# A change to a kernel

A Trainium2 kernel in raw Bass. Each change is traced through the code before it is run; then its result is given, and at the end why.

## The inputs

The reference program's inputs, by name, type and shape:

~~~text
x: float32 [16, 256, 128]
ctx_1024: float32 [16, 64, 128]
mask_BxS2_bf0: bool [16, 64]
mask_BxS2_bk0: bool [16, 64]
g_xattn: float32 [2]
g_ffn: float32 [2]
L0_xattn_Wq: float32 [128, 128]
L0_xattn_bq: float32 [128]
L0_xattn_Wk: float32 [128, 128]
L0_xattn_bk: float32 [128]
L0_xattn_Wv: float32 [128, 128]
L0_xattn_bv: float32 [128]
L0_xattn_Wo: float32 [128, 128]
L0_xattn_bo: float32 [128]
L0_ffn_router_w: float32 [128, 4]
L0_ffn_router_b: float32 [4]
L0_ffn_w1: float32 [4, 128, 512]
L0_ffn_w3: float32 [4, 128, 512]
L0_ffn_w2: float32 [4, 512, 128]
L1_xattn_ln_x_w: float32 [128]
L1_xattn_ln_x_b: float32 [128]
L1_xattn_ln_l_w: float32 [128]
L1_xattn_ln_l_b: float32 [128]
L1_xattn_Wq: float32 [128, 512]
L1_xattn_Wkv: float32 [128, 1024]
L1_xattn_q_scale: float32 [64]
L1_xattn_k_scale: float32 [64]
L1_xattn_Wo: float32 [512, 128]
L1_xattn_ln_o_w: float32 [128]
L1_xattn_ln_o_b: float32 [128]
L1_ffn_Wg: float32 [8, 128]
L1_ffn_routing_bias: float32 [8]
L1_ffn_W1: float32 [8, 341, 128]
L1_ffn_W2: float32 [8, 341, 128]
L1_ffn_W3: float32 [8, 128, 341]
L1_ffn_Ws1: float32 [341, 128]
L1_ffn_Ws2: float32 [341, 128]
L1_ffn_Ws3: float32 [128, 341]
~~~

## The kernel

This version passes the check below. Parts that the changes do not touch are left out, as marked.

~~~python
from contextlib import ExitStack
import concourse.bass as bass
import numpy as np
from concourse import mybir
F32 = mybir.dt.float32
F32R = mybir.dt.float32r
I32 = mybir.dt.int32
U8 = mybir.dt.uint8
ACT = mybir.ActivationFunctionType
ALU = mybir.AluOpType
AX = mybir.AxisListType
P = 128
NB, NT, NCTX = 16, 256, 64
# ... lines 14 to 17 left out
H1, C1 = 8, 64
# ... lines 19 to 21 left out
NEG = -float(np.finfo(np.float32).max)
# ... lines 23 to 33 left out
        self.sem, self.base, self.k, self.round, self.per = sem, 0, 0, 0, 0
    def start(self, i, per):
        self.round, self.per, self.k = i, per, 0
    def value(self):
        return self.round * self.per + (self.base + self.k)
    def end_body(self):
        assert self.k == self.per, (self.k, self.per)
    def end(self, rounds):
        self.base += rounds * self.per
        self.round, self.per, self.k = 0, 0, 0
# ... lines 44 to 52 left out
    scale = np.float32(C0 ** -0.5)
    rope = np.concatenate([cos[:, :NCTX], sin[:, :NCTX], cos[:, QPOS:] * scale, sin[:, QPOS:] * scale], 1)
    eye = np.eye(P, dtype=np.float32)
# ... lines 56 to 86 left out
    chunks = lambda w: w.reshape(w.shape[0], -1, P, P).transpose(2, 0, 1, 3).reshape(P, -1)
# ... lines 88 to 105 left out
def ffn_plan(layer):
    if layer == 0:
        n, f, chunks = E0, F0, 4
    else:
        n, f, chunks = E1 + 1, F1, 3
# ... lines 111 to 113 left out
    def __init__(self, layer, before=None, jobs=0):
        self.plan = ffn_plan(layer)
        self.units, self.experts, self.chunks = len(self.plan), self.plan[-1][0] + 1, self.plan[-1][1] + 1
# ... lines 117 to 127 left out
WA_COLS = 3 * H1 * C1
# ... lines 129 to 132 left out
        for at in range(0, cols, STAGE):
            jobs.append((src, at, dst, at, min(STAGE, cols - at)))
    return jobs
def build(nc, ins, out, stop="D"):
    ctx = ExitStack()
    JOBS = split_jobs()
# ... lines 139 to 142 left out
    with ctx:
        def sb(name, shape, dt=F32, scope=ctx):
            return scope.enter_context(nc.sbuf_tensor(name, shape, dt))
        def sem(name):
# ... lines 147 to 149 left out
        wa_hi, wa_lo = sb("wa_hi", [P, WA_COLS], F32R), sb("wa_lo", [P, WA_COLS], F32R)
# ... lines 151 to 159 left out
        kmask = sb("kmask", [P, NB, NCTX], U8)
        tg = sb("tg", [P, 4])
        stat = sb("stat", [P, 4, 6])
        mv = sb("mv", [P, 4, 2])
# ... lines 164 to 168 left out
        def col(name):
            k = COLS.index(name)
            return cols[:, k:k + 1]
# ... lines 172 to 174 left out
        eye = C("eye")
        bank = [ctx.enter_context(nc.psum_tensor(f"bank{i}", [P, 512], F32)) for i in range(8)]
# ... lines 177 to 214 left out
        cmp_gt = sb("cmp_gt", [P, 4, E1 * E1], scope=scope_f)
        cmp_eq = sb("cmp_eq", [P, 4, E1 * E1], scope=scope_f)
        g2 = sb("g2", [P, 4, 2 * E1], F32R, scope=scope_f)
        gT = sb("gT", [2 * E1, 2, BLK], F32R, scope=scope_f)
        scope_f.close()
# ... lines 220 to 234 stand in the diff
        qcT = sb("qcT", [P, 4, NT], scope=scope_c)
        kcT = sb("kcT", [P, 4, KEYS], scope=scope_c)
        sc = sb("sc", [P, 2, 4, KEYS], scope=scope_c)
        rs_qk = sb("rs_qk", [P, 3, 48], scope=scope_c)
        on1 = sb("on1", [P, 2, 2, P], scope=scope_c)
        smx = sb("smx", [P, 4, 4], scope=scope_c)
        smx2 = sb("smx2", [P, 4, 4], scope=scope_c)
        pcT = sb("pcT", [P, 3, 512], scope=scope_c)
        ocT = sb("ocT", [P, 4, NT], scope=scope_c)
        yn = sb("yn", [P, 2, P], scope=scope_c)
        qks = sb("qks", [P, 1], scope=scope_c)
        lno = sb("lno", [P, 2, P], scope=scope_c)
        scope_c.close()
        x_loaded, small_loaded = sem("x_loaded"), sem("small_loaded")
        staged = [sem("staged_0"), sem("staged_1")]
        split, split_hi = sem("split"), sem("split_hi")
        sel_ready = sem("sel_ready")
        rw_ready = sem("rw_ready")
        gate_ready = sem("gate_ready")
        stored = sem("stored")
        dve_own = Chain(sem("dve_own"))
        a_k, a_kdone, a_ctxdup, a_xq, a_t, a_xqT, a_qv, a_q, a_v, a_kb, a_s, a_sm, a_exp, a_pt, a_pT, a_pv, a_on, \
            a_ot, a_oT, a_y, a_x = (sem(n) for n in (
# ... lines 258 to 260 left out
        f_xn, f_t, f_xhi, f_xlo, f_lg, f_lgd, f_ex, f_g2, f_gt, f_gT = (sem(n) for n in (
            "f_xn", "f_x_turned", "f_x_hi", "f_x_lo", "f_logits", "f_logits_read", "f_gate_exp", "f_gate", "f_gate_turned", "f_gT"))
        f_up, f_silu, f_h, f_hi, f_lo, f_down, f_y, f_G, f_gbc, f_yg, f_acc, f_at, f_x = (sem(n) for n in (
            "f_up", "f_silu", "f_h", "f_h_hi", "f_h_lo", "f_down", "f_y", "f_gate_spread", "f_gate_bc", "f_yg",
            "f_acc", "f_acc_turned", "f_x"))
        ctx_loaded = sem("ctx_loaded")
        c_cn, c_ct, c_c32, c_chi, c_clo, c_setup = (sem(n) for n in (
            "c_ctx_rows", "c_ctx_turned", "c_ctx32", "c_ctx_hi", "c_ctx_lo", "c_setup"))
        c_xn, c_t, c_lat32, c_hi, c_lo, c_proj, c_qk, c_sq, c_ss, c_v, c_kn, c_qt, c_tev = (sem(n) for n in (
            "c_rows", "c_turned", "c_lat32", "c_kv_hi", "c_kv_lo", "c_projected", "c_qk_read", "c_squares", "c_sums",
            "c_values_read", "c_keys_normed", "c_qk_turned", "c_qk_turned_read"))
        c_s, c_sm, c_nb, c_exp, c_pt, c_pT0, c_pT1, c_pT2, c_pv, c_oT, c_y, c_yd, c_x, c_rq, c_on, c_ot = (sem(n) for n in (
# ... lines 273 to 278 stand in the diff
            a, y, s = buf[:, 0, 0:n], buf[:, 1, 0:n], buf[:, 2, 0:n]
            def link(ins):
                dve_own.k += 1
                ins.then_inc(dve_own.sem, 1)
                dve.wait_ge(dve_own.sem, dve_own.value())
            if least is None:
                link(dve.tensor_scalar(a, v, mul, add, ALU.mult, ALU.add))
# ... lines 286 to 294 left out
        RSQRT_STEPS = 12
        def linker(dve):
            def link(ins):
                dve_own.k += 1
                ins.then_inc(dve_own.sem, 1)
                dve.wait_ge(dve_own.sem, dve_own.value())
# ... lines 301 to 303 left out
        def _(sp):
# ... lines 305 to 309 left out
            for n, (src, at, _, _, width) in enumerate(JOBS[:JOBS_C] if stop < "C" else JOBS):
                if n == JOBS_C:
                    sp.wait_ge(f_x, NBLK)
                    sp.dma_start(ctxr[:, :, :], ins["ctx"].rearrange("(t p) d -> p t d", p=P)).then_inc(ctx_loaded, 16)
                if n >= 2:
                    sp.wait_ge(split, n - 1)
                sp.dma_start(stage[:, n % 2, 0:width], ins[src][:, at:at + width]).then_inc(staged[n % 2], 16)
# ... lines 317 to 328 left out
        def _(pool):
            def split_job(n):
                src, at, dst, to, width = JOBS[n]
                hi, lo = {"w": (w_hi, w_lo), "wa": (wa_hi, wa_lo)}[dst]
                st = stage[:, n % 2, 0:width]
                pool.wait_ge(staged[n % 2], 16 * (n // 2 + 1))
                pool.tensor_scalar(hi[:, to:to + width], st, 1.0, None, ALU.mult).then_inc(split_hi, 1)
# ... lines 336 to 361 left out
        def _(pe):
# ... lines 363 to 422 left out
            def ffn(L):
# ... lines 424 to 470 left out
                def spread(n, e, k):
# ... lines 472 to 475 left out
                    at = (L.sel0 + e - L.gated0) * P
                    pe.matmul(bank[6][:, :], sel[0:2 * E, at:at + P], gT[0:2 * E, k, :], start=True,
                              stop=True).then_inc(f_G, 1)
                def one_block(i, k, more):
# ... lines 480 to 497 left out
                    if k == 1:
                        for u in (U - 2, U - 1):
                            down(blk * U + u, u, 1, blk * X + L.plan[u][0])
                        acc_turn(blk, 1, blk + 2 if more else blk + 1)
# ... lines 502 to 504 left out
                pe.wait_ge(split, L.jobs)
                with pe.Fori(0, NBLK // 2 - 1) as i:
                    one_block(i, 0, True)
                    one_block(i, 1, True)
                one_block(NBLK // 2 - 1, 0, True)
# ... lines 510 to 575 stand in the diff
                for it in range(4):
                    h = 2 * g + it // 2
# ... lines 578 to 592 stand in the diff
            def c_out(n):
                pe.wait_ge(c_oT, 4 * n + 4)
                for t in range(2):
                    for g in range(4):
# ... lines 597 to 640 stand in the diff
            def pass_c():
                for half in range(2):
                    pe.wait_ge(c_cn, half + 1)
                    for t in range(4):
                        mm = pe.transpose(bank[half][:, t * P:(t + 1) * P], ctxr[:, 4 * half + t, :], eye)
                    mm.then_inc(c_ct, 1)
# ... lines 647 to 664 stand in the diff
            if stop >= "C":
                pass_c()
            if stop >= "D":
                ffn(L1)
        @block.scalar
        def _(act):
            act.wait_ge(small_loaded, SMALL)
            act.activation(tg[:, :], row("g"), ACT.Tanh).then_inc(gate_ready, 1)
            act.copy(sel[:, :], C("sel")).then_inc(rw_ready, 1)
            def a_ctxdup_copy(i):
                act.wait_ge(a_qv, i)
                src = ctxT[:, ds(i * P, P)].rearrange("p (b j) -> p b j", b=2)
                for d in range(2):
                    ins_ = act.copy(ctxdup[:, :, d, :], src)
                ins_.then_inc(a_ctxdup, 1)
# ... lines 680 to 683 left out
            def a_body(i, last):
# ... lines 685 to 694 left out
                act.copy(pT[:, 4:8, :].rearrange("p a b -> p (a b)"), bank[6][:, :]).then_inc(a_pT, 1)
                act.wait_ge(a_ot, i + 1)
                act.copy(oT[:, :, 192:256], bank[7][:, P:2 * P].rearrange("p (b j) -> p b j", b=2)).then_inc(a_oT, 1)
# ... lines 698 to 702 left out
            def ffn(L):
                U, X, E = L.units, L.experts, L.E
                def x_hi(n, k):
                    act.wait_ge(f_t, L.blocks + n + 1)
                    act.copy(xs_hi[:, k, :], bank[7][:, :]).then_inc(f_xhi, 1)
# ... lines 708 to 710 left out
                def gates_in(n, k):
                    act.wait_ge(f_gt, L.blocks + n + 1)
                    act.copy(gT[0:2 * E, k, :], bank[7][0:2 * E, :]).then_inc(f_gT, 1)
                def unit(n, u, k):
# ... lines 715 to 720 left out
                    act.copy(h_hi[0:width, s, :], h32[0:width, s, :]).then_inc(f_hi, 1)
                def gate_bc(n, e, k):
# ... lines 723 to 726 left out
                    act.copy(g_bc[:, (k * X + e) % 2, :], bank[6][:, :]).then_inc(f_gbc, 1)
                def one_block(i, k, more):
                    blk = i * 2 + k
                    for u, (e, c, *_) in enumerate(L.plan):
# ... lines 731 to 735 left out
                        if more and u == SLOT_LOGITS + 2:
                            gate_exp(blk + 1)
                        if more and u == SLOT_GATE_TURN + 1:
                            gates_in(blk + 1, 1 - k)
                x_hi(0, 0)
                gate_exp(0)
                gates_in(0, 0)
                with act.Fori(0, NBLK // 2 - 1) as i:
                    one_block(i, 0, True)
# ... lines 745 to 786 stand in the diff
                act.copy(pcT[0:NCTX, 2, :], bank[2 + (3 * g + 2) % 2][0:NCTX, :]).then_inc(c_pT2, 1)
# ... lines 788 to 820 stand in the diff
                for half in range(2):
                    act.wait_ge(c_ct, half + 1)
                    act.wait_ge(c_clo, half)
                    act.activation(sq[:, :], bank[half][:, :], ACT.Identity, scale=col("ln_x_w"),
                                   bias=col("ln_x_b")).then_inc(c_c32, 1)
                    act.wait_ge(c_c32, half + 1)
# ... lines 827 to 845 stand in the diff
                pass_c()
            if stop >= "D":
                ffn(L1)
        @block.vector
        def _(dve):
            link = linker(dve)
            def waited(it=0):
                dve.memset(hold[:, it:it + 1], 0.0)
            def a_rows(i):
                for b in range(2):
                    dve.bn_stats(stat[:, b, :], x[:, ds(i * 4 + 2 * b + 1, 1), :].rearrange("p a d -> p (a d)"))\
                       .then_inc(dve_own.sem, 1)
                    dve_own.k += 1
                dve.wait_ge(dve_own.sem, dve_own.value())
                waited()
                for b in range(2):
                    ins_ = dve.bn_aggr(mv[:, b, :], stat[:, b, :])
# ... lines 863 to 865 left out
                for b in range(2):
                    ins_ = dve.tensor_scalar(xq[:, b, :], x[:, ds(i * 4 + 2 * b + 1, 1), :].rearrange("p a d -> p (a d)"),
                                             mv[:, b, 0:1], r[:, b:b + 1], ALU.subtract, ALU.mult)
                ins_.then_inc(a_xq, 1)
            ROWS_STEPS = 2 + 1 + RSQRT_STEPS
            def wide(ap, n):
                return ap.unsqueeze(1).to_broadcast([P, n, ap.shape[1]])
            def a_operands(i):
# ... lines 874 to 885 left out
                ins_ = dve.tensor_tensor(vt, v3(0, 256), wide(row("bv"), 2), ALU.add)
                ins_.then_inc(a_v, 1)
                dve.wait_ge(a_v, i + 1)
            def a_vbd(i):
                dve.tensor_tensor(vbd[:, :, :, :].rearrange("p b h c -> p (b h) c"),
                                  vtmp[:, :].rearrange("p (h c) -> p h c", c=16), wide(C("vhalf"), 16),
                                  ALU.mult).then_inc(a_kb, 1)
            def a_body(i, last):
                dve.wait_ge(a_s, i + 1)
                for g in range(4):
                    ins_ = dve.tensor_tensor(sm[:, 4 * g:4 * g + 4, :],
# ... lines 897 to 926 left out
            for r0, c0, n in ((0, 0, E0), (2 * E0, E0, E1)):
                ins_ = dve.tensor_copy(rw_r[:, r0:r0 + n], rw[:, c0:c0 + n])
# ... lines 929 to 937 left out
            for half in range(2):
                kr = krope[:, half * 512:(half + 1) * 512].rearrange("p (b j) -> p b j", j=NCTX)
                kt = ktmp[:, :].rearrange("p (b j) -> p b j", j=NCTX)
# ... lines 941 to 955 left out
            steps = 2 + 2 + 1 + ROWS_STEPS + 1
# ... lines 957 to 964 left out
            def ffn(L):
                U, X, E = L.units, L.experts, L.E
                def rows_in(n):
# ... lines 968 to 971 left out
                    for t in range(4):
                        ins_ = dve.bn_aggr(mv[:, t, :], stat[:, t, :])
                    link(ins_)
                    r = rsqrt(dve, mv[:, :, 1], 4, 1.0, LN_EPS)
                    for t in range(4):
                        ins_ = dve.tensor_scalar(xn[:, t, :], x[:, ds(n * 4 + t, 1), :].rearrange("p a d -> p (a d)"),
# ... lines 978 to 1024 left out
                def weigh_expert(blk, e, k):
# ... lines 1026 to 1028 left out
                    if e == 0:
                        to = acc[:, k, :]
                        dve.wait_ge(f_at, L.blocks + (blk if k == 0 else blk - 1))
                    else:
                        to = yg[:, e % 2, :]
                        done = blk * (X - 1) + e - 1
                        dve.wait_ge(f_acc, L.adds + (done - 1 if e > 2 else blk * (X - 1)))
                    if e < L.gated0:
                        dve.tensor_scalar(to, y, tg[:, L.g:L.g + 1], None, ALU.mult).then_inc(f_yg, 1)
                    else:
                        dve.wait_ge(f_gbc, L.gates + blk * E + (e - L.gated0) + 1)
                        dve.tensor_tensor(to, y, g_bc[:, (k * X + e) % 2, :], ALU.mult).then_inc(f_yg, 1)
# ... lines 1041 to 1082 left out
            def c_rows(n):
                for t in range(2):
                    ins_ = dve.bn_stats(stat[:, t, :], x[:, ds(n * 2 + t, 1), :].rearrange("p a d -> p (a d)"))
                link(ins_)
                waited()
                for t in range(2):
                    ins_ = dve.bn_aggr(mv[:, t, :], stat[:, t, :])
                link(ins_)
                r = rsqrt(dve, mv[:, 0:2, 1], 2, 1.0 + LN_EPS, LN_EPS * LN_EPS)
                for t in range(2):
# ... lines 1093 to 1102 stand in the diff
                dve.tensor_reduce(ss[0:r, j, :], sq[0:r, :].rearrange("p (h c) -> p h c", h=H1), AX.X, ALU.add)\
                   .then_inc(c_ss, 1)
            def c_norms(n):
                dve.wait_ge(c_ss, 5 * n + 5)
                y = rsqrt(dve, ss[:, :, :].rearrange("p j h -> p (j h)"), 40, 0.0, 0.0, least=1e-24, buf=rs_qk)
                dve.wait_ge(c_qk, 5 * n + 5)
                for t in range(3):
                    r = TILE_ROWS[t]
                    k3 = k32[0:r, t, :].rearrange("p (h c) -> p h c", h=H1)
                    ins_ = dve.tensor_tensor(k3, k3, y[0:r, 16 + 8 * t:24 + 8 * t].unsqueeze(2).to_broadcast([r, H1, C1]),
# ... lines 1113 to 1153 stand in the diff
                m = 4 * n + g
                small = smx if g % 2 == 0 else smx2
                dve.wait_ge(c_pv, m + 1)
                link(dve.reciprocal(small[:, 3, :], small[:, 2, :]))
                if not isinstance(n, int) or m >= 2:
                    dve.wait_ge(c_ot, m - 1)
                inv = small[:, 3, :].rearrange("p (h t) -> p h t", h=2).unsqueeze(3).to_broadcast([P, 2, 2, C1])
# ... lines 1161 to 1170 stand in the diff
                    ins_ = dve.bn_aggr(mv[:, 2 + t, :], stat[:, 2 + t, :])
# ... lines 1172 to 1219 stand in the diff
                    link(dve.tensor_scalar(lno[:, k, :], row(name), tg[:, 1:2], None, ALU.mult))
                dve.tensor_scalar(qks[:, :], col("q_scale"), col("k_scale"), float(C1 ** 0.5), ALU.mult, ALU.mult)\
                   .then_inc(c_setup, 1)
                for half in range(2):
                    for t in range(4):
                        ins_ = dve.bn_stats(stat[:, t, :], ctxr[:, 4 * half + t, :])
                    link(ins_)
                    for t in range(4):
                        ins_ = dve.bn_aggr(mv[:, t, :], stat[:, t, :])
                    link(ins_)
                    r = rsqrt(dve, mv[:, :, 1], 4, 1.0, LN_EPS)
                    for t in range(4):
                        c_ = ctxr[:, 4 * half + t, :]
                        ins_ = dve.tensor_scalar(c_, c_, mv[:, t, 0:1], r[:, t:t + 1], ALU.subtract, ALU.mult)
                    ins_.then_inc(c_cn, 1)
                    dve.wait_ge(c_cn, half + 1)
                for half in range(2):
                    dve.wait_ge(c_chi, half + 1)
                    a, b = half * 512, (half + 1) * 512
                    dve.tensor_tensor(ctx_lo[:, a:b], sq[:, :], ctx_hi[:, a:b].bitcast(F32), ALU.subtract)\
# ... lines 1240 to 1266 stand in the diff
            if stop >= "C":
                pass_c()
            if stop >= "D":
                ffn(L1)
def kernel(**inputs):
# ... lines 1272 to 1281 left out
~~~

## The check

Each version is built for the chip and then run in the instruction-level simulator with its race detector on. The run must end, and the outputs must be finite and agree with the reference within bounds. A version can fail by a data race, a semaphore race, a deadlock, NaN or inf, wrong values, a read of memory that it has not written, or a refusal by the build. The simulator fills memory that was never written with NaN and refuses most reads of bytes that still belong to an earlier tile.

## Change 1, to the kernel above

~~~diff
--- before.py
+++ after.py
@@ -220,15 +220,14 @@
         scope_c = ExitStack()
         KEYS = NT + NCTX
         ctx_hi, ctx_lo = (sb(n, [P, NB * NCTX], F32R, scope=scope_c) for n in ("ctx_hi", "ctx_lo"))
-        kneg = sb("kneg", [P, NB, NCTX], scope=scope_c)
         key_row = sb("key_row", [P, KEYS], scope=scope_c)
-        ctxr = sb("ctxr", [P, NB // 2, P], scope=scope_c)
         latn = sb("latn", [P, 2, P], scope=scope_c)
         lat32 = sb("lat32", [P, NT], scope=scope_c)
-        kv_hi, kv_lo = (sb(n, [P, KEYS], F32R, scope=scope_c) for n in ("kv_hi", "kv_lo"))
+        kv_hi, kv_lo = (sb(n, [P, 2, KEYS], F32R, scope=scope_c) for n in ("kv_hi", "kv_lo"))
         q32 = sb("q32", [P, 2, 512], scope=scope_c)
+        ctxr = q32[:, :, :].rearrange("p t (a d) -> p (t a) d", a=4)
         k32 = sb("k32", [P, 3, 512], scope=scope_c)
-        v32 = sb("v32", [P, 3, 512], scope=scope_c)
+        v32 = sb("v32", [P, 2, 3, 512], scope=scope_c)
         sq = sb("sq", [P, 512], scope=scope_c)
         ss = sb("ss", [P, 5, H1], scope=scope_c)
         rq = sb("rq", [P, 2, H1], scope=scope_c)
@@ -273,6 +272,11 @@
             "c_scores", "c_masked", "c_bias", "c_exp", "c_p_turned", "c_pT0", "c_pT1", "c_pT2", "c_pv",
             "c_oT", "c_y", "c_y_read", "c_x", "c_rq", "c_on", "c_o_turned"))
         TILE_ROWS = (P, P, NCTX)
+        CHUNKS = (("q", 0), ("k", 0), ("k", 1), ("q", 2), ("k", 2), ("k", 3))
+        def nothing():
+            pass
+        def n_from(n, first):
+            return not isinstance(n, int) or n >= first
         ds = bass.ds
         def rsqrt(dve, v, n, mul, add, least=None, buf=None):
             buf = rs if buf is None else buf
@@ -510,66 +514,73 @@
                 one_block(NBLK // 2 - 1, 1, False)
             def c_turn(n):
                 pe.wait_ge(c_xn, n + 1)
-                if not isinstance(n, int) or n > 0:
-                    pe.wait_ge(c_v, 3 * n - 1)
+                if n_from(n, 2):
+                    pe.wait_ge(c_oT, 4 * n - 6)
                 for t in range(2):
-                    mm = pe.transpose(bank[5][:, t * P:(t + 1) * P], latn[:, t, :], eye)
+                    mm = pe.transpose(bank[7][:, t * P:(t + 1) * P], latn[:, t, :], eye)
                 mm.then_inc(c_t, 1)
-            def c_project(n, j):
+            def c_project(n, par, j):
                 if j == 0:
                     pe.wait_ge(c_lo, n + 1)
+                    if n_from(n, 1):
+                        pe.wait_ge(c_v, 3 * n - 1)
                 elif j == 1:
-                    pe.wait_ge(c_v, 3 * n)
+                    if n_from(n, 1):
+                        pe.wait_ge(c_v, 3 * n)
                 elif j < 5:
                     pe.wait_ge(c_qk, 5 * n + j - 1)
-                elif j == 5:
-                    pe.wait_ge(c_tev, 6 * n + 6)
-                elif j == 7:
+                elif j < 7:
+                    pe.wait_ge(c_tev, 6 * n + 11 - j)
+                else:
                     pe.wait_ge(c_v, 3 * n + 1)
                 t, w0 = (j, 0) if j < 2 else (j - 2, 512) if j < 5 else (j - 5, 1024)
                 r = TILE_ROWS[t]
-                for q, (xt, wt) in enumerate(((kv_hi, wa_hi), (kv_hi, wa_lo), (kv_lo, wa_hi))):
-                    mm = pe.matmul(bank[5 + j % 2][0:r, :], xt[:, t * P:t * P + r], wt[:, w0:w0 + 512],
-                                   start=(q == 0), stop=(q == 2))
+                hi, lo = kv_hi[:, par, t * P:t * P + r], kv_lo[:, par, t * P:t * P + r]
+                for q, (xt, wt) in enumerate(((hi, wa_hi), (hi, wa_lo), (lo, wa_hi))):
+                    mm = pe.matmul(bank[5 + j % 2][0:r, :], xt, wt[:, w0:w0 + 512], start=(q == 0), stop=(q == 2))
                 mm.then_inc(c_proj, 1)
             def c_turn_qk(n, f):
                 to = bank[5 + f % 2]
                 if f < 2:
                     pe.wait_ge(c_qk, 5 * n + 5)
-                    for c in (0, 1):
-                        for t in range(2):
-                            at = (2 * f + c) * P
-                            mm = pe.transpose(to[:, c * NT + t * P:c * NT + (t + 1) * P], q32[:, t, at:at + P], eye)
                 else:
                     pe.wait_ge(c_tev, 6 * n + f - 1)
+                kind, c = CHUNKS[f]
+                if kind == "q":
+                    for k in (0, 1):
+                        for t in range(2):
+                            at = (c + k) * P
+                            mm = pe.transpose(to[:, k * NT + t * P:k * NT + (t + 1) * P], q32[:, t, at:at + P], eye)
+                else:
                     pe.wait_ge(c_kn, n + 1)
                     for t in range(3):
                         r = TILE_ROWS[t]
-                        mm = pe.transpose(to[:, t * P:t * P + r], k32[0:r, t, (f - 2) * P:(f - 1) * P], eye[0:r, 0:r])
+                        mm = pe.transpose(to[:, t * P:t * P + r], k32[0:r, t, c * P:(c + 1) * P], eye[0:r, 0:r])
                 mm.then_inc(c_qt, 1)
-            def c_scores(n, g):
-                if g == 0:
-                    pe.wait_ge(c_tev, 6 * n + 6)
-                for it in range(4):
-                    z, h, t = 4 * g + it, it // 2, it % 2
-                    if not isinstance(n, int) or 16 * n + z >= 2:
+            def c_scores(n, g, half):
+                pe.wait_ge(c_tev, 6 * n + (2, 3, 5, 6)[g])
+                for t in range(2):
+                    z = 4 * g + 2 * half + t
+                    if n_from(n, 1) or z >= 2:
                         pe.wait_ge(c_sm, 16 * n + z - 1)
-                    pe.matmul(bank[z % 2][:, 0:KEYS], qcT[64 * h:64 * h + 64, g, t * P:(t + 1) * P],
-                              kcT[64 * h:64 * h + 64, g, :], start=True, stop=True).then_inc(c_s, 1)
+                    pe.matmul(bank[z % 2][:, 0:KEYS], qcT[64 * half:64 * half + 64, g, t * P:(t + 1) * P],
+                              kcT[64 * half:64 * half + 64, g, :], start=True, stop=True).then_inc(c_s, 1)
             def c_turn_p(n, g, kt):
                 m = 4 * n + g
                 before, count = ((c_pT1, m), (c_pT2, m), (c_pT0, m + 1))[kt]
                 if kt == 0:
-                    pe.wait_ge(c_exp, m + 1)
-                pe.wait_ge(before, count)
+                    pe.wait_ge(c_exp, 2 * m + 2)
+                if n_from(n, 1) or count > 0:
+                    pe.wait_ge(before, count)
                 r = TILE_ROWS[kt]
                 for it in range(4):
                     mm = pe.transpose(bank[2 + (3 * g + kt) % 2][0:r, it * P:(it + 1) * P],
                                       sc[:, g % 2, it, kt * P:kt * P + r], eye)
                 mm.then_inc(c_pt, 1)
-            def c_values(n, g):
+            def c_values(n, par, g):
                 m = 4 * n + g
-                pe.wait_ge(c_on, m)
+                if n_from(n, 1) or m > 0:
+                    pe.wait_ge(c_on, m)
                 pe.wait_ge(c_v, 3 * n + 3)
                 pe.wait_ge(c_pT1, m + 1)
                 pe.wait_ge(c_pT2, m + 1)
@@ -578,15 +589,18 @@
                     for kt in range(3):
                         r = TILE_ROWS[kt]
                         mm = pe.matmul(bank[4][:, it * C1:(it + 1) * C1], pcT[0:r, kt, it * P:(it + 1) * P],
-                                       v32[0:r, kt, h * C1:(h + 1) * C1], start=(kt == 0), stop=(kt == 2),
+                                       v32[0:r, par, kt, h * C1:(h + 1) * C1], start=(kt == 0), stop=(kt == 2),
                                        skip_group_check=True)
                 mm.then_inc(c_pv, 1)
-            def c_turn_o(n, g):
+            def c_turn_o(n, g, more2=True):
                 m = 4 * n + g
                 pe.wait_ge(c_on, m + 1)
-                pe.wait_ge(c_oT, m)
-                if g == 0:
+                if n_from(n, 1) or m > 0:
+                    pe.wait_ge(c_oT, m)
+                if g == 0 and n_from(n, 1):
                     pe.wait_ge(c_yd, n)
+                if g == 2:
+                    pe.wait_ge(c_lat32, n + 3 if more2 else NB)
                 for t in range(2):
                     mm = pe.transpose(bank[7][:, t * P:(t + 1) * P], on1[:, g % 2, t, :], eye)
                 mm.then_inc(c_ot, 1)
@@ -597,44 +611,60 @@
                         mm = pe.matmul(bank[7][:, t * P:(t + 1) * P], ocT[:, g, t * P:(t + 1) * P], wo1[:, g, :],
                                        start=(g == 0), stop=(g == 3))
                 mm.then_inc(c_y, 1)
-            def c_slot0(n, more, before):
-                c_scores(n, 1)
+            def c_slot(n, par, g, first, second, ahead):
+                if ahead:
+                    c_scores(*ahead, 0)
+                first()
                 for kt in range(3):
-                    c_turn_p(n, 0, kt)
-                if more:
-                    for j in range(4):
-                        c_project(n + 1, j)
-                if before is not None:
-                    c_turn_o(before, 3)
-                c_values(n, 0)
-                if before is not None:
-                    c_out(before)
-            def c_body(n, more, more2):
-                for g in (1, 2):
-                    c_scores(n, g + 1)
-                    for kt in range(3):
-                        c_turn_p(n, g, kt)
-                    if more and g == 1:
-                        c_project(n + 1, 4)
-                    if more and g == 2:
-                        for f in range(3):
+                    c_turn_p(n, g, kt)
+                if ahead:
+                    c_scores(*ahead, 1)
+                second()
+                c_values(n, par, g)
+            def c_slot0(n, par, more, first_one):
+                def first():
+                    c_project(n, par, 7)
+                    if more:
+                        c_project(n + 1, 1 - par, 0)
+                def second():
+                    if more:
+                        c_project(n + 1, 1 - par, 1)
+                        c_project(n + 1, 1 - par, 2)
+                    if not first_one:
+                        c_turn_o(n - 1, 3)
+                c_slot(n, par, 0, first, second, (n, 1))
+            def c_body(n, par, more, more2):
+                def first1():
+                    if more:
+                        c_project(n + 1, 1 - par, 3)
+                    if n_from(n, 1):
+                        c_out(n - 1)
+                    if more:
+                        c_project(n + 1, 1 - par, 4)
+                c_slot(n, par, 1, first1, lambda: c_turn_o(n, 0), (n, 2))
+                def first2():
+                    if more:
+                        c_turn_qk(n + 1, 0)
+                        c_turn_qk(n + 1, 1)
+                def second2():
+                    if more:
+                        c_turn_qk(n + 1, 2)
+                    c_turn_o(n, 1)
+                c_slot(n, par, 2, first2, second2, (n, 3))
+                def first3():
+                    if more:
+                        for f in range(3, 6):
                             c_turn_qk(n + 1, f)
-                    c_turn_o(n, g - 1)
-                    c_values(n, g)
-                for kt in range(3):
-                    c_turn_p(n, 3, kt)
-                c_turn_o(n, 2)
-                if more:
-                    for f in range(3, 6):
-                        c_turn_qk(n + 1, f)
-                c_values(n, 3)
-                if more:
-                    for j in range(5, 8):
-                        c_project(n + 1, j)
+                def second3():
                     if more2:
                         c_turn(n + 2)
-                    c_scores(n + 1, 0)
-                    c_slot0(n + 1, more2, n)
+                    if more:
+                        c_project(n + 1, 1 - par, 5)
+                        c_project(n + 1, 1 - par, 6)
+                    c_turn_o(n, 2, more2)
+                c_slot(n, par, 3, first3, second3, (n + 1, 0) if more else None)
+                if more:
+                    c_slot0(n + 1, 1 - par, more2, False)
                 else:
                     c_turn_o(n, 3)
                     c_out(n)
@@ -647,18 +677,22 @@
                 c_turn(0)
                 pe.wait_ge(split, JOBS_C)
                 for j in range(5):
-                    c_project(0, j)
+                    c_project(0, 0, j)
                 for f in range(6):
                     c_turn_qk(0, f)
-                for j in range(5, 8):
-                    c_project(0, j)
+                c_project(0, 0, 5)
+                c_project(0, 0, 6)
                 c_turn(1)
-                c_scores(0, 0)
-                c_slot0(0, True, None)
-                with pe.Fori(0, NB - 2) as i:
-                    c_body(i, True, True)
-                c_body(NB - 2, True, False)
-                c_body(NB - 1, False, False)
+                c_scores(0, 0, 0)
+                c_scores(0, 0, 1)
+                c_slot0(0, 0, True, True)
+                c_body(0, 0, True, True)
+                with pe.Fori(0, (NB - 4) // 2) as i:
+                    c_body(2 * i + 1, 1, True, True)
+                    c_body(2 * i + 2, 0, True, True)
+                c_body(NB - 3, 1, True, True)
+                c_body(NB - 2, 0, True, False)
+                c_body(NB - 1, 1, False, False)
             if stop >= "B":
                 pe.wait_ge(rw_ready, 1)
                 ffn(L0)
@@ -745,42 +779,47 @@
                     one_block(i, 1, True)
                 one_block(NBLK // 2 - 1, 0, True)
                 one_block(NBLK // 2 - 1, 1, False)
-            def c_inputs(n):
+            def c_inputs(n, par):
                 act.wait_ge(c_t, n + 1)
-                act.activation(lat32[:, :], bank[5][:, 0:NT], ACT.Identity, scale=col("ln_l_w"),
+                act.activation(lat32[:, :], bank[7][:, 0:NT], ACT.Identity, scale=col("ln_l_w"),
                                bias=col("ln_l_b")).then_inc(c_lat32, 1)
                 act.wait_ge(c_lat32, n + 1)
-                act.wait_ge(c_proj, 8 * n)
-                act.copy(kv_hi[:, 0:NT], lat32[:, :])
-                act.copy(kv_hi[:, NT:KEYS], ctx_hi[:, ds(n * NCTX, NCTX)].bitcast(F32)).then_inc(c_hi, 1)
+                if n_from(n, 2):
+                    act.wait_ge(c_proj, 8 * n - 8)
+                act.copy(kv_hi[:, par, 0:NT], lat32[:, :])
+                act.copy(kv_hi[:, par, NT:KEYS], ctx_hi[:, ds(n * NCTX, NCTX)].bitcast(F32)).then_inc(c_hi, 1)
             def c_qk_in(n, j):
                 r = TILE_ROWS[j if j < 2 else j - 2]
+                to = q32[0:r, j, :] if j < 2 else k32[0:r, j - 2, :]
                 act.wait_ge(c_proj, 8 * n + j + 1)
-                act.wait_ge(c_ss, 5 * n + j)
-                act.activation(sq[0:r, :], bank[5 + j % 2][0:r, :], ACT.Square).then_inc(c_sq, 1)
-                to = q32[0:r, j, :] if j < 2 else k32[0:r, j - 2, :]
                 act.copy(to, bank[5 + j % 2][0:r, :]).then_inc(c_qk, 1)
+                if n_from(n, 1) or j > 0:
+                    act.wait_ge(c_ss, 5 * n + j)
+                act.wait_ge(c_qk, 5 * n + j + 1)
+                act.activation(sq[0:r, :], to, ACT.Square).then_inc(c_sq, 1)
             def c_turned_in(n, f):
                 act.wait_ge(c_qt, 6 * n + f + 1)
-                if f < 2:
-                    act.copy(qcT[:, 2 * f:2 * f + 2, :].rearrange("p a b -> p (a b)"), bank[5 + f % 2][:, :])\
+                kind, c = CHUNKS[f]
+                if kind == "q":
+                    act.copy(qcT[:, c:c + 2, :].rearrange("p a b -> p (a b)"), bank[5 + f % 2][:, :])\
                        .then_inc(c_tev, 1)
                 else:
-                    act.activation(kcT[:, f - 2, :], bank[5 + f % 2][:, 0:KEYS], ACT.Copy, scale=qks[:, 0:1])\
+                    act.activation(kcT[:, c, :], bank[5 + f % 2][:, 0:KEYS], ACT.Copy, scale=qks[:, 0:1])\
                        .then_inc(c_tev, 1)
-            def c_exps(n, g):
+            def c_exps(n, g, half):
                 m = 4 * n + g
-                act.wait_ge(c_nb, m + 1)
-                for it in range(4):
+                act.wait_ge(c_nb, 2 * m + half + 1)
+                small = smx if g % 2 == 0 else smx2
+                h = 2 * g + half
+                for it in (2 * half, 2 * half + 1):
                     s_ = sc[:, g % 2, it, :]
-                    small = smx if g % 2 == 0 else smx2
-                    h = 2 * g + it // 2
                     ins_ = act.activation(s_, s_, ACT.Exp, scale=rq[:, it % 2, h:h + 1], bias=small[:, 1, it:it + 1],
                                           accum_out=small[:, 2, it:it + 1])
                 ins_.then_inc(c_exp, 1)
             def c_p_in(n, g):
                 m = 4 * n + g
-                act.wait_ge(c_pv, m)
+                if n_from(n, 1) or m > 0:
+                    act.wait_ge(c_pv, m)
                 act.wait_ge(c_pt, 3 * m + 1)
                 act.copy(pcT[:, 0, :], bank[2 + (3 * g) % 2][:, :]).then_inc(c_pT0, 1)
                 act.wait_ge(c_pt, 3 * m + 3)
@@ -788,33 +827,47 @@
             def c_o_in(n, g):
                 act.wait_ge(c_ot, 4 * n + g + 1)
                 act.copy(ocT[:, g, :], bank[7][:, 0:NT]).then_inc(c_oT, 1)
-            def c_slot0(n, more, before):
-                c_p_in(n, 0)
-                c_exps(n, 1)
+            def c_slot(n, g, before, first, after, ahead):
+                before()
+                if ahead:
+                    c_exps(*ahead, 0)
+                first()
+                c_p_in(n, g)
+                after()
+                if ahead:
+                    c_exps(*ahead, 1)
+            def c_slot0(n, more, first_one):
+                def after():
+                    if more:
+                        c_qk_in(n + 1, 0)
+                c_slot(n, 0, nothing, nothing, after, (n, 1))
                 if more:
-                    for j_ in range(4):
-                        c_qk_in(n + 1, j_)
-                if before is not None:
-                    c_o_in(before, 3)
-            def c_body(n, more, more2):
-                for g in (1, 2):
-                    c_p_in(n, g)
-                    c_exps(n, g + 1)
-                    if more and g == 1:
+                    c_qk_in(n + 1, 1)
+                    c_qk_in(n + 1, 2)
+                if not first_one:
+                    c_o_in(n - 1, 3)
+            def c_body(n, par, more, more2):
+                def after1():
+                    if more:
+                        c_qk_in(n + 1, 3)
                         c_qk_in(n + 1, 4)
-                    if more and g == 2:
-                        for f in range(3):
-                            c_turned_in(n + 1, f)
-                    c_o_in(n, g - 1)
-                c_p_in(n, 3)
+                def turned(*chunks):
+                    def step():
+                        if more:
+                            for f in chunks:
+                                c_turned_in(n + 1, f)
+                    return step
+                c_slot(n, 1, nothing, nothing, after1, (n, 2))
+                c_o_in(n, 0)
+                c_slot(n, 2, turned(0), turned(1), nothing, (n, 3))
+                turned(2)()
+                c_o_in(n, 1)
+                c_slot(n, 3, turned(3, 4), turned(5), nothing, (n + 1, 0) if more else None)
+                if more2:
+                    c_inputs(n + 2, par)
                 c_o_in(n, 2)
                 if more:
-                    for f in range(3, 6):
-                        c_turned_in(n + 1, f)
-                    if more2:
-                        c_inputs(n + 2)
-                    c_exps(n + 1, 0)
-                    c_slot0(n + 1, more2, n)
+                    c_slot0(n + 1, more2, False)
                 else:
                     c_o_in(n, 3)
             def pass_c():
@@ -827,19 +880,23 @@
                     act.copy(ctx_hi[:, half * 512:(half + 1) * 512], sq[:, :]).then_inc(c_chi, 1)
                 act.wait_ge(c_chi, 2)
                 act.wait_ge(c_clo, 2)
-                c_inputs(0)
+                c_inputs(0, 0)
                 for j in range(5):
                     c_qk_in(0, j)
                 act.wait_ge(c_setup, 1)
                 for f in range(6):
                     c_turned_in(0, f)
-                c_inputs(1)
-                c_exps(0, 0)
-                c_slot0(0, True, None)
-                with act.Fori(0, NB - 2) as i:
-                    c_body(i, True, True)
-                c_body(NB - 2, True, False)
-                c_body(NB - 1, False, False)
+                c_inputs(1, 1)
+                c_exps(0, 0, 0)
+                c_exps(0, 0, 1)
+                c_slot0(0, True, True)
+                c_body(0, 0, True, True)
+                with act.Fori(0, (NB - 4) // 2) as i:
+                    c_body(2 * i + 1, 1, True, True)
+                    c_body(2 * i + 2, 0, True, True)
+                c_body(NB - 3, 1, True, True)
+                c_body(NB - 2, 0, True, False)
+                c_body(NB - 1, 1, False, False)
             if stop >= "B":
                 ffn(L0)
             if stop >= "C":
@@ -1093,10 +1150,10 @@
                     ins_ = dve.tensor_scalar(latn[:, t, :], x[:, ds(n * 2 + t, 1), :].rearrange("p a d -> p (a d)"),
                                              mv[:, t, 0:1], r[:, t:t + 1], ALU.subtract, ALU.mult)
                 ins_.then_inc(c_xn, 1)
-            def c_inputs(n):
+            def c_inputs(n, par):
                 dve.wait_ge(c_hi, n + 1)
-                dve.tensor_tensor(kv_lo[:, 0:NT], lat32[:, :], kv_hi[:, 0:NT].bitcast(F32), ALU.subtract)
-                dve.tensor_copy(kv_lo[:, NT:KEYS], ctx_lo[:, ds(n * NCTX, NCTX)].bitcast(F32)).then_inc(c_lo, 1)
+                dve.tensor_tensor(kv_lo[:, par, 0:NT], lat32[:, :], kv_hi[:, par, 0:NT].bitcast(F32), ALU.subtract)
+                dve.tensor_copy(kv_lo[:, par, NT:KEYS], ctx_lo[:, ds(n * NCTX, NCTX)].bitcast(F32)).then_inc(c_lo, 1)
             def c_sum(n, j):
                 r = TILE_ROWS[j if j < 2 else j - 2]
                 dve.wait_ge(c_sq, 5 * n + j + 1)
@@ -1113,41 +1170,42 @@
                                              ALU.mult)
                 ins_.then_inc(c_kn, 1)
             def c_rq_in(n):
-                if not isinstance(n, int) or n > 0:
-                    dve.wait_ge(c_exp, 4 * n)
+                if n_from(n, 1):
+                    dve.wait_ge(c_exp, 8 * n)
                 dve.tensor_copy(rq[:, :, :].rearrange("p t h -> p (t h)"), rs_qk[:, 1, 0:16]).then_inc(c_rq, 1)
-            def c_values_in(n):
-                for t in range(3):
-                    r = TILE_ROWS[t]
-                    if t == 0:
-                        dve.wait_ge(c_pv, 4 * n)
-                    dve.wait_ge(c_proj, 8 * n + 6 + t)
-                    dve.tensor_copy(v32[0:r, t, :], bank[5 + (5 + t) % 2][0:r, :]).then_inc(c_v, 1)
+            def c_value_in(n, par, t):
+                r = TILE_ROWS[t]
+                if n_from(n, 2):
+                    dve.wait_ge(c_pv, 4 * n - 4)
+                dve.wait_ge(c_proj, 8 * n + 6 + t)
+                dve.tensor_copy(v32[0:r, par, t, :], bank[5 + (5 + t) % 2][0:r, :]).then_inc(c_v, 1)
             def c_mask_row(n):
-                dve.tensor_copy(key_row[:, NT:KEYS], kneg[:, ds(n, 1), :].rearrange("p a j -> p (a j)"))\
+                dve.tensor_scalar(key_row[:, NT:KEYS], kmask[:, ds(n, 1), :].rearrange("p a j -> p (a j)"), 1.0,
+                                  -NEG / 2, ALU.subtract, ALU.mult)\
                    .then_inc(dve_own.sem, 1)
                 dve_own.k += 1
-            def c_masked(n, g):
+            def c_masked(n, g, half):
                 m = 4 * n + g
                 small = smx if g % 2 == 0 else smx2
-                if not isinstance(n, int) or m >= 2:
+                if n_from(n, 1) or m >= 2:
                     dve.wait_ge(c_pt, 3 * (m - 1))
-                for it in range(4):
+                for it in (2 * half, 2 * half + 1):
                     z = 4 * g + it
                     dve.wait_ge(c_s, 16 * n + z + 1)
                     waited(it)
                     dve.tensor_tensor_reduce(sc[:, g % 2, it, :], bank[z % 2][:, 0:KEYS], key_row[:, :], 1.0, NEG,
                                              ALU.add, ALU.max, small[:, 0, it:it + 1]).then_inc(c_sm, 1)
-                dve.wait_ge(c_sm, 16 * n + 4 * g + 4)
-                if g == 0:
+                if g == 0 and half == 0:
+                    c_rq_in(n)
                     dve.wait_ge(c_rq, n + 1)
-                rq_g = rq[:, :, 2 * g:2 * g + 2].rearrange("p t h -> p h t")
-                dve.scalar_tensor_tensor(out=small[:, 1, :].rearrange("p (h t) -> p h t", h=2),
-                                         in0=small[:, 0, :].rearrange("p (h t) -> p h t", h=2), scalar=-1.0, in1=rq_g,
-                                         op0=ALU.mult, op1=ALU.mult).then_inc(c_nb, 1)
+                dve.wait_ge(c_sm, 16 * n + 4 * g + 2 * half + 2)
+                dve.scalar_tensor_tensor(out=small[:, 1, 2 * half:2 * half + 2], in0=small[:, 0, 2 * half:2 * half + 2],
+                                         scalar=-1.0, in1=rq[:, :, 2 * g + half], op0=ALU.mult, op1=ALU.mult)\
+                   .then_inc(c_nb, 1)
             def c_p_in(n, g):
                 m = 4 * n + g
-                dve.wait_ge(c_pv, m)
+                if n_from(n, 1) or m > 0:
+                    dve.wait_ge(c_pv, m)
                 dve.wait_ge(c_pt, 3 * m + 2)
                 dve.tensor_copy(pcT[:, 1, :], bank[2 + (3 * g + 1) % 2][:, :]).then_inc(c_pT1, 1)
             def c_o_in(n, g):
@@ -1161,10 +1219,13 @@
                 dve.tensor_tensor(on1[:, g % 2, :, :].rearrange("p t (h c) -> p h t c", h=2),
                                   bank[4][:, 0:4 * C1].rearrange("p (h t c) -> p h t c", h=2, t=2), inv, ALU.mult)\
                    .then_inc(c_on, 1)
+            def c_out_in(n):
+                dve.wait_ge(c_y, n + 1)
+                dve.tensor_copy(yn[:, :, :].rearrange("p a b -> p (a b)"), bank[7][:, 0:NT]).then_inc(c_yd, 1)
             def c_add(n):
-                dve.wait_ge(c_y, n + 1)
+                dve.wait_ge(c_yd, n + 1)
                 for t in range(2):
-                    ins_ = dve.bn_stats(stat[:, 2 + t, :], bank[7][:, t * P:(t + 1) * P])
+                    ins_ = dve.bn_stats(stat[:, 2 + t, :], yn[:, t, :])
                 link(ins_)
                 waited()
                 for t in range(2):
@@ -1172,48 +1233,63 @@
                 link(ins_)
                 r = rsqrt(dve, mv[:, 2:4, 1], 2, 1.0, LN_EPS)
                 for t in range(2):
-                    ins_ = dve.tensor_scalar(yn[:, t, :], bank[7][:, t * P:(t + 1) * P], mv[:, 2 + t, 0:1], r[:, t:t + 1],
+                    ins_ = dve.tensor_scalar(yn[:, t, :], yn[:, t, :], mv[:, 2 + t, 0:1], r[:, t:t + 1],
                                              ALU.subtract, ALU.mult)
-                ins_.then_inc(c_yd, 1)
-                dve.wait_ge(c_yd, n + 1)
+                link(ins_)
                 link(dve.tensor_tensor(yn[:, :, :], yn[:, :, :], wide(lno[:, 0, :], 2), ALU.mult))
                 link(dve.tensor_tensor(yn[:, :, :], yn[:, :, :], wide(lno[:, 1, :], 2), ALU.add))
                 xs = x[:, ds(n * 2, 2), :]
                 dve.tensor_tensor(xs, xs, yn[:, :, :], ALU.add).then_inc(c_x, 1)
-            def c_slot0(n, more):
-                c_masked(n, 1)
-                c_p_in(n, 0)
+            def c_slot(n, g, ahead, before, first, second):
+                if before:
+                    c_o_in(*before)
+                if ahead:
+                    c_masked(*ahead, 0)
+                first()
+                c_p_in(n, g)
+                if ahead:
+                    c_masked(*ahead, 1)
+                second()
+            def c_slot0(n, par, more, first_one):
+                def first():
+                    c_value_in(n, par, 2)
+                def second():
+                    if more:
+                        for j in range(3):
+                            c_sum(n + 1, j)
+                c_slot(n, 0, (n, 1), None if first_one else (n - 1, 3), first, second)
+            def c_body(n, par, more, more2):
+                def first1():
+                    if n_from(n, 1):
+                        c_out_in(n - 1)
+                def second1():
+                    if more:
+                        c_sum(n + 1, 3)
+                        c_sum(n + 1, 4)
+                        c_norms(n + 1)
+                c_slot(n, 1, (n, 2), (n, 0), first1, second1)
+                c_slot(n, 2, (n, 3), (n, 1), nothing, lambda: c_rows(n + 2) if more2 else None)
                 if more:
-                    for j_ in range(4):
-                        c_sum(n + 1, j_)
-                c_o_in(n, 0)
-            def c_body(n, more, more2):
-                for g in (1, 2):
-                    c_masked(n, g + 1)
-                    c_p_in(n, g)
-                    if g == 1:
-                        if more:
-                            c_sum(n + 1, 4)
-                            c_norms(n + 1)
-                    if g == 2 and more2:
-                        c_rows(n + 2)
-                    c_o_in(n, g)
-                c_p_in(n, 3)
+                    c_mask_row(n + 1)
+                    dve.wait_ge(dve_own.sem, dve_own.value())
+                def second3():
+                    if more:
+                        c_value_in(n + 1, 1 - par, 0)
+                        c_value_in(n + 1, 1 - par, 1)
+                    if more2:
+                        c_inputs(n + 2, par)
+                    if n_from(n, 1):
+                        c_add(n - 1)
+                c_slot(n, 3, (n + 1, 0) if more else None, (n, 2), nothing, second3)
                 if more:
-                    c_rq_in(n + 1)
-                    c_mask_row(n + 1)
-                c_o_in(n, 3)
-                if more:
-                    c_values_in(n + 1)
-                    if more2:
-                        c_inputs(n + 2)
-                    c_masked(n + 1, 0)
-                    c_slot0(n + 1, more2)
-                c_add(n)
+                    c_slot0(n + 1, 1 - par, more2, False)
+                else:
+                    c_o_in(n, 3)
+                    c_out_in(n)
+                    c_add(n)
             def pass_c():
                 dve_own.start(0, 0)
                 dve.wait_ge(ctx_loaded, 16)
-                link(dve.tensor_scalar(kneg[:, :, :], kmask[:, :, :], 1.0, -NEG / 2, ALU.subtract, ALU.mult))
                 link(dve.memset(key_row[:, :], 0.0))
                 link(dve.memset(ss[:, :, :], 1.0))
                 for k, name in enumerate(("ln_o_w", "ln_o_b")):
@@ -1240,27 +1316,31 @@
                        .then_inc(c_clo, 1)
                 dve.wait_ge(c_clo, 2)
                 c_rows(0)
-                c_inputs(0)
-                for j_ in range(5):
-                    c_sum(0, j_)
+                c_inputs(0, 0)
+                for j in range(5):
+                    c_sum(0, j)
                 c_norms(0)
-                c_rq_in(0)
                 c_mask_row(0)
                 c_rows(1)
-                c_values_in(0)
-                c_inputs(1)
-                c_masked(0, 0)
-                c_slot0(0, True)
+                c_value_in(0, 0, 0)
+                c_value_in(0, 0, 1)
+                c_inputs(1, 1)
+                c_masked(0, 0, 0)
+                c_masked(0, 0, 1)
+                c_slot0(0, 0, True, True)
+                c_body(0, 0, True, True)
                 dve_own.settle()
-                steps = RSQRT_STEPS + 4 + (2 + RSQRT_STEPS) + 1 + (2 + RSQRT_STEPS + 2)
-                with dve.Fori(0, NB - 2) as i:
-                    dve_own.start(i, steps)
-                    c_body(i, True, True)
+                steps = RSQRT_STEPS + 4 + (2 + RSQRT_STEPS) + 1 + (2 + RSQRT_STEPS + 3)
+                with dve.Fori(0, (NB - 4) // 2) as i:
+                    dve_own.start(i, 2 * steps)
+                    c_body(2 * i + 1, 1, True, True)
+                    c_body(2 * i + 2, 0, True, True)
                     dve_own.end_body()
-                dve_own.end(NB - 2)
+                dve_own.end((NB - 4) // 2)
                 dve_own.start(0, 0)
-                c_body(NB - 2, True, False)
-                c_body(NB - 1, False, False)
+                c_body(NB - 3, 1, True, True)
+                c_body(NB - 2, 0, True, False)
+                c_body(NB - 1, 1, False, False)
                 dve_own.settle()
             if stop >= "B":
                 ffn(L0)
~~~

### Trace

1. Hunks in order.
- Allocation: `kneg` and the separate `ctxr` go. `kv_hi`/`kv_lo` and `v32` gain a parity dimension, and `ctxr` becomes a view of `q32`.
- Helpers: `CHUNKS`, `nothing`, `n_from`.
- PE: `c_turn` moves from bank 5 to bank 7. Projections, turns, half-group scores and the slots are reordered. The loop becomes 6 trips of two bodies.
- ACT: `c_inputs` reads bank 7, `c_qk_in` squares from SBUF, `c_exps` runs per half, slots match.
- DVE: `c_value_in`, `c_mask_row` from `kmask`, half `c_masked`, new `c_out_in`, `c_add` from `yn`, new `steps`.

2. Space per partition. Removed: `kneg` 4096 B and `ctxr` 4096 B. Added: kv 2·320·4 = 2560 B and `v32` 3·512·4 = 6144 B. The net is +512 B. The total cannot be formed from the printed lines, and the growth is small.

3. Is the view legal, and is it dead before `q32` is written? The shape is 2·4 blocks of 128 with strides 512 and 128, which merge to [P, 8, 128]. The DMA waits `f_x, NBLK` as before. The first overwrite is `c_qk_in(0, 0)` after `c_proj` 1. PE increments that after both halves' `ctxr` transposes, and the Trainium skill says matmuls complete in program order. DVE's writes precede `c_cn`. The alias holds.

4. Banks 5 and 6.
- j=0 (bank 5) waits `c_v, 3 * n - 1`, which is the previous j=6 read. j=1 (bank 6) waits 3n, the previous j=7 read.
- j=2..4 wait `c_qk, 5 * n + j - 1`, the copy of j-2. The Square no longer reads the bank.
- Turn f=0,1 waits `c_qk` 5n+5; later turns wait `c_tev` 6n+f-1, the copy of f-2.
- j=5 (bank 6) waits 6n+6, the copy of f=5. j=6 waits 6n+5. j=7 waits `c_v` 3n+1.
Every reuse is ordered.

5. Do the scores find their chunks? The order is q01, k0, k1, q23, k2, k3, so the needed counts are 2, 3, 5, 6, exactly `(2, 3, 5, 6)[g]`. Old readers: f=0 for n+1 is turned in slot 2, after scores (n,0) and (n,1). f=3 comes in slot 3, after scores (n,3,1), issued in slot 2. PE order plus `c_qt` protects both `qcT` and `kcT`.

6. Bank 7 now serves three uses.
- `c_turn(n+2)` in slot 3 waits `c_oT, 4 * n - 6` with n+2, giving 4n+2, so o-turns 0 and 1 have been read.
- `c_turn_o(n, 2)` waits `c_lat32` n+3, so the latent turn has been read. In bodies 14 and 15 it waits 16, the last count.
- `c_out(n-1)` waits `c_oT` 4n; `c_turn_o(n, 0)` waits `c_yd, n`.
Question: does `c_turn_o(0, 0)` overwrite the `c_turn(1)` result early, as it has no lat32 wait? Its `c_on` 1 comes from DVE after `c_inputs(1, 1)`, which waits `c_hi` 2, which follows `c_lat32` 2. Closed. `c_turn(1)` itself follows projections that waited `c_lo` 1, hence the read for n=0.

7. Parity buffers. `c_inputs(n+2, par)` on ACT waits `c_proj` 8n+8, all projections of n; DVE's `kv_lo` follows through `c_hi`. `c_value_in(n+1, 1-par)` waits `c_pv` 4n, so values of n-1 are finished. Loop n starts at 1, so a symbolic `n_from(..., 2)` on n+1 or n+2 is never below 2. `lat32` and `latn` rewrites come after `c_inputs(n+1)` on DVE, through `c_xn` and `c_t`.

8. `c_qk_in` copies before waiting `c_ss`. Does that overwrite `k32` or `q32` too soon? PE's `c_proj` for n+1 follows all turns of n, and those of the "k" chunks waited `c_kn`. The Square waits its own `c_qk` and the prior `c_ss`. `c_norms` waits five sums, so all Squares have read k32 before scaling. Safe.

9. Softmax scratch. Group m reuses the parity of m-2. Masking waits `c_pt` 3(m-1), the end of turn m-2. `c_o_in(m-2)` precedes `c_masked(m, 0)` in each DVE slot, including 3 to 0 across bodies, so `small[:, 2]` has been read before ACT refills it. Halves touch columns 0:2 and 2:4. `rq[:, :, 2 * g + half]` is two tiles of one head, matching `it = 2*half+t`. `c_rq_in` waits `c_exp` 8n, two increments per group times four. `c_exp, 2 * m + 2` covers both halves.

10. Mask row: the u8 value minus 1, times -NEG/2, gives 0 or NEG/2 as `kneg` did. `key_row` is rewritten after `c_masked(n, 3, 1)`, whose `c_sm` was waited, and the write is waited before group 0 of n+1. In the prologue, `c_rows(1)` links cover it.

11. Deadlock walk, middle trip n=5.
- Slot 0: PE scores (5,1,0), project (5,7), project (6,0), turns, scores (5,1,1), projects (6,1) and (6,2). Project (6,2) needs `c_qk` 31, which ACT gives after `c_p_in` and before exps (5,1,1). DVE value t=2 supplies `c_v` 18 before its `c_p_in`.
- Slot 1: ACT `c_qk_in(6, 4)` needs `c_ss` 34 from DVE `c_sum(6, 3)`, which follows masked (5,2,1). That needs scores issued after the p-turns, whose ACT copy came first. No cycle. `c_out(4)` needs `c_oT` 20, given at ACT slot 0's end.
- Slot 2: turns 0 and 1 need `c_kn` 7, from DVE slot 1. ACT `turned(0)` then exps.
- Slot 3: PE turn 5 needs `c_tev` 40, given by `turned(3, 4)` before the exps. `c_turn_o(5, 2)` needs `c_lat32` 8; ACT gives it after exps (6,0,1), whose scores precede `second`. DVE values need `c_proj` 54 and 55, issued before that turn.
Everything advances. The last body has `ahead` None and ends turn 3, `c_out(15)`, `c_out_in`, `c_add` on matching counts.

12. `yn` and the chain. `c_out_in` copies bank 7; `c_add` waits `c_yd`. The next overwrite is a slot later, after linked `c_o_in` operations, so reads are finished. `c_add` now has 2 + 12 + 3 links. Per body: norms 12, reciprocals 4, rows 14, mask 1, add 17, which is the printed `steps`. Two bodies give `2 * steps`, and 6 rounds cover n=1..12, followed by 13, 14, 15.

13. P-turn banks 2 and 3 and bank 4 keep their waits; only waits for zero are skipped. The `tensor_scalar` on u8 SBUF input is an ordinary operand, as the old `kneg` line was.

14. Weighing: no fault was found. The riskiest new access is `c_turn(n + 2)` into bank 7 between output turns, closed by `pe.wait_ge(c_lat32, n + 3 if more2 else NB)` and the 4n-6 wait. The forecast is a pass; the residual risk lies in the unformed space total and unseen lines.

Verdict before the run: it passes the check (chance of passing: 83 in 100).

### Result

The version passed the check.

## Why change 1 passed

A near version failed with a data race:

~~~text
RaceCondition: Single-core race (core 0)
WRITE(smx) without proper synchronization with prior op READ(smx) which is DVE instruction #1145, but this WRITE is only synchronized with DVE instructions through #1144.
Prior Instruction I-8558 : DVE Reciprocal wait:S[c_pv]>=1 out=[dt.float32@smx_set+12:[[16, 128], [1, 4]]] in=[dt.float32@smx_set+8:[[16, 128], [1, 4]]]  update:S[dve_own]++1
[cut]
~~~

From that version to this one (the hunks that bear on the fault; 9 others are left out):

~~~diff
--- before.py
+++ after.py
@@ -1235,8 +1242,8 @@
                 dve.tensor_tensor(xs, xs, yn[:, :, :], ALU.add).then_inc(c_x, 1)
             def c_slot(n, g, ahead, before, first, second):
+                if before:
+                    c_o_in(*before)
                 if ahead:
                     c_masked(*ahead, 0)
-                if before:
-                    c_o_in(*before)
                 first()
                 c_p_in(n, g)
~~~

The tightest place is the reuse of `smx` and `smx2`, which alternate by group. ACT's Exp for group m writes its sums into `small[:, 2, ...]`, the row that DVE's `dve.reciprocal(small[:, 3, :], small[:, 2, :])` reads for group m-2. ACT waits only for `c_nb`, so the reciprocal must be finished before that increment. In DVE's `c_slot` the lines `if before:` / `c_o_in(*before)` stand ahead of `c_masked(*ahead, 0)`, and `link` waits for the reciprocal. `c_nb` then carries that order to ACT.

The near version called `c_masked(*ahead, 0)` first. Its message names a Reciprocal with `S[c_pv]>=1`, reading `smx_set+8` and writing `smx_set+12`: group 0, rows 2 and 3. In slot 1 of n=0, `c_masked(0, 2, 0)` raised `c_nb` to 5 before that reciprocal, and ACT's `c_exps(0, 2, 0)` waits for exactly 5. The cut message does not print the writer. It is likely this Exp's `accum_out`, and "only synchronized with DVE instructions through #1144", one short of the Reciprocal, fits that.

The deciding rule is in the message: a write must be synchronized with the prior read. The Trainium skill describes engines as independent processors, synchronized only through semaphores. The near version on a chip was not run.

The trace in hindsight. The forecast was right. Step 9 decided it: "`c_o_in(m-2)` precedes `c_masked(m, 0)` in each DVE slot" is the order that the near version lacked, though step 14 ranked bank 7 as riskier. Step 12 has one loose claim: "The next overwrite is a slot later". In a looped body `c_add(n - 1)` ends slot 3 and `c_out_in(n)` comes in slot 1 of the next body, two slots on; only the last body has it directly after `c_o_in(n, 3)`. The ordering conclusion stands. Step 11 says that turns 0 and 1 need `c_kn` 7, but `CHUNKS[0]` is a "q" chunk, so turn 0 waits only for `c_qk` and only turn 1 waits for `c_kn`; the walk still closes. Step 12's 12 links per `rsqrt` rest on left-out lines. Step 13 leans on the old `kneg` line for the u8 operand. The pass settles, for the build and simulator only, the space total in step 2 and that operand.

To carry over. When a softmax is split into halves and software-pipelined over two alternating scratch buffers, check that the last read of the old group's sums has completed before the semaphore that releases the other engine's first write to that buffer.
